# A change to a kernel

A Trainium2 kernel in Tile. Each change is traced through the code before it is run; then its result is given, and at the end why.

## The inputs

From the reference program:

~~~python
kernel_name = 'mk_recurrent_d2_jaxref_r4_4bec4d'
~~~

The reference program's inputs, by name, type and shape:

~~~text
L0_attn_out: float32 [4, 1024, 256]
L0_attn_W_write: float32 [256, 256]
L0_attn_W_read: float32 [256, 256]
L0_attn_W_alpha: float32 [2, 256]
L0_attn_W_beta: float32 [2, 256]
L0_attn_A_log: float32 [2]
L0_attn_dt_bias: float32 [2]
L0_ffn_Wr1: float32 [256, 64]
L0_ffn_br1: float32 [64]
L0_ffn_Wr2: float32 [64, 8]
L0_ffn_br2: float32 [8]
L0_ffn_Ws1: float32 [256, 1024]
L0_ffn_bs1: float32 [1024]
L0_ffn_Ws2: float32 [1024, 256]
L0_ffn_bs2: float32 [256]
L0_ffn_We1: float32 [8, 256, 1024]
L0_ffn_be1: float32 [8, 1024]
L0_ffn_We2: float32 [8, 1024, 256]
L0_ffn_be2: float32 [8, 256]
L1_attn_in_proj_w: float32 [1024, 256]
L1_attn_conv_w: float32 [512, 1, 4]
L1_attn_conv_b: float32 [512]
L1_attn_x_proj_w: float32 [48, 512]
L1_attn_dt_proj_w: float32 [512, 16]
L1_attn_dt_proj_b: float32 [512]
L1_attn_A_log: float32 [512, 16]
L1_attn_D_skip: float32 [512]
L1_attn_out_proj_w: float32 [256, 512]
L1_ffn_w1_w: float32 [1024, 256]
L1_ffn_w1_s: float32 [1024]
L1_ffn_w2_w: float32 [1024, 256]
L1_ffn_w2_s: float32 [1024]
L1_ffn_h1_w: float32 [1024, 1024]
L1_ffn_h1_s: float32 [1024]
L1_ffn_h2_w: float32 [1024, 1024]
L1_ffn_h2_s: float32 [1024]
L1_ffn_w3_w: float32 [256, 1024]
L1_ffn_w3_s: float32 [256]
~~~

## The kernel

This version passes the check below.

~~~python
from contextlib import ExitStack
import concourse.bass as bass
from concourse import mybir
from concourse._compat import with_exitstack
F32 = mybir.dt.float32
AF = mybir.ActivationFunctionType
ALU = mybir.AluOpType
AX = mybir.AxisListType
PSUM = bass.MemoryType.PSUM
DRAM = bass.MemoryType.DRAM
P = 128
B, T, D = 4, 1024, 256
NT = B * T // P
NC = T // P
H = 2
E = 8
FF = 1024
NF = FF // P
DI = 512
NCH = DI // P
NS = 16
BLK = 512
NBLK = B * T // BLK
TPB = BLK // P
LN_EPS = 1e-5
MASKED = -1e30
def rsqrt_cols(nc, pool, out, v, n):
    t = pool.tile([P, n], F32, tag="rsq", name="rsq")
    nc.scalar.activation(t, v, AF.Sqrt)
    nc.vector.reciprocal(out, t)
    nc.vector.tensor_tensor(t, out, out, ALU.mult)
    nc.vector.tensor_tensor(t, t, v, ALU.mult)
    nc.vector.tensor_scalar(t, t, -0.5, 1.5, ALU.mult, ALU.add)
    nc.vector.tensor_tensor(out, out, t, ALU.mult)
def layernorm(nc, pool, x, n):
    st = pool.tile([P, n, 6], F32, tag="lnst", name="lnst")
    mv = pool.tile([P, n, 2], F32, tag="lnmv", name="lnmv")
    ve = pool.tile([P, n], F32, tag="lnve", name="lnve")
    r = pool.tile([P, n], F32, tag="lnr", name="lnr")
    for t in range(n):
        nc.vector.bn_stats(st[:, t, :], x[:, t, :])
        nc.vector.bn_aggr(mv[:, t, :], st[:, t, :])
    nc.vector.tensor_scalar(ve, mv[:, :, 1], LN_EPS, None, ALU.add)
    rsqrt_cols(nc, pool, r, ve, n)
    for t in range(n):
        nc.vector.tensor_scalar(
            x[:, t, :], x[:, t, :], mv[:, t, 0:1], r[:, t : t + 1], ALU.subtract, ALU.mult
        )
def log1p_exp_parts(nc, z, m, u):
    nc.vector.scalar_tensor_tensor(m, z, -1.0, z, ALU.mult, ALU.min)
    nc.scalar.activation(m, m, AF.Exp)
    nc.gpsimd.tensor_scalar(u, m, 1.0, 1.0, ALU.mult, ALU.add)
def softplus_end(nc, out, z, m, u):
    nc.vector.scalar_tensor_tensor(m, u, 1.0, m, ALU.subtract, ALU.subtract)
    nc.scalar.activation(u, u, AF.Ln)
    nc.gpsimd.tensor_tensor(u, u, m, ALU.subtract)
    nc.vector.scalar_tensor_tensor(out, z, 0.0, u, ALU.max, ALU.add)
def over(ap, axis, n):
    ap = ap.unsqueeze(axis)
    shape = list(ap.shape)
    shape[axis] = n
    return ap.to_broadcast(shape)
class Layer0:
    def __init__(self, tc, a, x1d, const, w8):
        self.tc, self.nc, self.a, self.x1d, self.const, self.w8 = tc, tc.nc, a, x1d, const, w8
    def pools(self, ctx):
        tc, nc, a = self.tc, self.nc, self.a
        pool = lambda name, bufs, **k: ctx.enter_context(tc.tile_pool(name=name, bufs=bufs, **k))
        self.keep = keep = pool("keep", 1)
        self.xns = [keep.tile([P, NC, D], F32, tag=f"xns{b}", name="xns") for b in range(B)]
        self.xT = [keep.tile([P, 2, T], F32, tag=f"xT{b}", name="xT") for b in range(B)]
        self.acc = [keep.tile([P, NC, D], F32, tag=f"acc{b}", name="acc") for b in range(B)]
        xr = a["x"].rearrange("b (t p) d -> b p t d", p=P)
        for b in range(B):
            nc.sync.dma_start(out=self.xns[b], in_=xr[b])
        self.wv = keep.tile([P, 2, D + 4], F32, tag="wv", name="wv")
        nc.scalar.dma_start(out=self.wv, in_=a["wv"].rearrange("(c p) e -> p c e", p=P))
        self.wr1 = keep.tile([P, 2, 64], F32, tag="wr1", name="wr1")
        nc.scalar.dma_start(out=self.wr1, in_=a["wr1"].rearrange("(c p) e -> p c e", p=P))
        self.wread = keep.tile([P, 2, D], F32, tag="wread", name="wread")
        nc.scalar.dma_start(out=self.wread, in_=a["wread"].rearrange("(c p) e -> p c e", p=P))
        self.wr2 = keep.tile([64, E + 1], F32, tag="wr2", name="wr2")
        nc.scalar.dma_start(out=self.wr2, in_=a["wr2"])
        self.hb = keep.tile([P, 4 + E], F32, tag="hb", name="hb")
        nc.scalar.dma_start(out=self.hb, in_=a["hb"])
        self.b1 = keep.tile([P, E + 1, NF], F32, tag="b1", name="b1")
        nc.scalar.dma_start(out=self.b1, in_=a["b1"].rearrange("p (e f) -> p e f", f=NF))
        self.b2 = keep.tile([E + 1, D], F32, tag="b2", name="b2")
        nc.scalar.dma_start(out=self.b2, in_=a["b2"])
        self.masks = keep.tile([P, 10, P], F32, tag="masks", name="masks")
        nc.scalar.dma_start(out=self.masks, in_=a["masks"].rearrange("p (m k) -> p m k", k=P))
        self.ones = keep.tile([P, P], F32, tag="ones", name="ones")
        nc.gpsimd.memset(self.ones, 1.0)
        col = lambda n: keep.tile([P, NT, H], F32, tag=n, name="col")
        self.rn, self.beta, self.g, self.cum = col("rn"), col("beta"), col("g"), col("cum")
        self.necum, self.ecum, self.etail, self.etot = (
            col("necum"), col("ecum"), col("etail"), col("etot"),
        )
        self.w9 = keep.tile([P, NT, E + 1], F32, tag="w9", name="w9")
        self.hid = pool("hid", 9)
        self.fin = pool("fin", 2)
        self.psm = pool("psm", 2, space=PSUM)
        self.psa = pool("psa", 4, space=PSUM)
    def ps(self, shape):
        return self.psa.tile(shape, F32, tag="att", name="att")
    def stage_a(self):
        nc, ident = self.nc, self.const["ident"]
        with self.tc.tile_pool(name="sta", bufs=2) as sp, self.tc.tile_pool(name="sta1", bufs=1) as s1:
            ss = s1.tile([P, NT * H], F32, name="ss")
            ab = self.ps([P, NT, 4])
            for b in range(B):
                x, xT = self.xns[b], self.xT[b]
                layernorm(nc, sp, x, NC)
                sq = sp.tile([P, NC * H, P], F32, tag="sq", name="sq")
                xh = x.rearrange("p t (h k) -> p (t h) k", h=H)
                nc.gpsimd.tensor_tensor(sq, xh, xh, ALU.mult)
                nc.vector.tensor_reduce(ss[:, b * NC * H : (b + 1) * NC * H], sq, AX.X, ALU.add)
                for t in range(0, NC, 2):
                    pt = self.ps([P, 2, 2 * P])
                    for d in range(2):
                        for k in range(2):
                            nc.tensor.transpose(
                                pt[:, d, bass.ts(k, P)], x[:, t + k, bass.ts(d, P)], ident
                            )
                    nc.scalar.copy(xT[:, :, bass.ds(t * P, 2 * P)], pt)
                for t in range(NC):
                    for d in range(2):
                        nc.tensor.matmul(
                            out=ab[:, b * NC + t, :], lhsT=xT[:, d, bass.ts(t, P)],
                            rhs=self.wv[:, d, D : D + 4], start=d == 0, stop=d == 1,
                        )
            nc.vector.tensor_scalar(ss, ss, 1e-24, None, ALU.max)
            rsqrt_cols(nc, sp, self.rn.rearrange("p t h -> p (t h)"), ss, NT * H)
            nc.scalar.activation(self.beta, ab[:, :, 0:2], AF.Sigmoid)
            z = s1.tile([P, NT, H], F32, name="z")
            nc.vector.tensor_tensor(z, ab[:, :, 2:4], over(self.hb[:, 0:2], 1, NT), ALU.add)
            m = s1.tile([P, NT, H], F32, name="m")
            u = s1.tile([P, NT, H], F32, name="u")
            log1p_exp_parts(nc, z, m, u)
            softplus_end(nc, z, z, m, u)
            na = s1.tile([P, H], F32, name="na")
            nc.scalar.activation(na, self.hb[:, 2:4], AF.Exp)
            nc.vector.tensor_scalar(na, na, -1.0, None, ALU.mult)
            nc.vector.tensor_tensor(self.g, z, over(na, 1, NT), ALU.mult)
            gf = self.g.rearrange("p t h -> p (t h)")
            cs = self.ps([P, 2, NT * H])
            nc.tensor.matmul(out=cs[:, 0, :], lhsT=self.masks[:, 0, :], rhs=gf, start=True, stop=True)
            nc.tensor.matmul(out=cs[:, 1, :], lhsT=self.ones, rhs=gf, start=True, stop=True)
            flat = lambda c: c.rearrange("p t h -> p (t h)")
            nc.vector.tensor_copy(flat(self.cum), cs[:, 0, :])
            nc.vector.tensor_tensor(flat(self.etail), cs[:, 1, :], flat(self.cum), ALU.subtract)
            nc.scalar.activation(self.etail, self.etail, AF.Exp)
            nc.scalar.activation(flat(self.etot), cs[:, 1, :], AF.Exp)
            nc.scalar.activation(self.ecum, self.cum, AF.Exp)
            nc.vector.tensor_scalar(self.necum, self.ecum, -1.0, None, ALU.mult)
            lg = self.ps([P, NT, E])
            for k in range(NBLK):
                b, t0 = divmod(k * TPB, NC)
                hp = self.ps([64, BLK])
                for d in range(2):
                    nc.tensor.matmul(
                        out=hp, lhsT=self.wr1[:, d, :], rhs=self.xT[b][:, d, bass.ds(t0 * P, BLK)],
                        start=d == 0, stop=d == 1,
                    )
                hr = sp.tile([64, BLK], F32, tag="hr", name="hr")
                nc.vector.tensor_scalar(hr, hp, self.wr2[:, E : E + 1], 0.0, ALU.add, ALU.max)
                for t in range(TPB):
                    nc.tensor.matmul(
                        out=lg[:, k * TPB + t, :], lhsT=hr[:, bass.ts(t, P)], rhs=self.wr2[:, 0:E],
                        start=True, stop=True,
                    )
            gt = s1.tile([P, NT, E], F32, name="gt")
            r = s1.tile([P, NT], F32, name="r")
            nc.vector.tensor_tensor(gt, lg, over(self.hb[:, 4 : 4 + E], 1, NT), ALU.add)
            nc.vector.tensor_reduce(r, gt, AX.X, ALU.max)
            nc.vector.tensor_tensor(gt, gt, over(r, 2, E), ALU.subtract)
            nc.scalar.activation(gt, gt, AF.Exp)
            nc.vector.tensor_reduce(r, gt, AX.X, ALU.add)
            nc.vector.reciprocal(r, r)
            nc.vector.tensor_tensor(gt, gt, over(r, 2, E), ALU.mult)
            cnt = s1.tile([P, NT, E], F32, name="cnt")
            lt = self.masks[:, 9, 0 : E * E].rearrange("p (i j) -> p i j", j=E)
            for b in range(B):
                gb = gt[:, bass.ts(b, NC), :]
                gj, gi = over(gb, 2, E), over(gb, 3, E)
                above = sp.tile([P, NC, E, E], F32, tag="above", name="above")
                tied = sp.tile([P, NC, E, E], F32, tag="tied", name="tied")
                nc.vector.tensor_tensor(above, gj, gi, ALU.is_gt)
                nc.vector.tensor_tensor(tied, gj, gi, ALU.is_equal)
                nc.vector.tensor_tensor(tied, tied, over(lt, 1, NC), ALU.mult)
                nc.vector.tensor_tensor(above, above, tied, ALU.add)
                nc.vector.tensor_reduce(cnt[:, bass.ts(b, NC), :], above, AX.X, ALU.add)
            nc.vector.tensor_scalar(cnt, cnt, 1.5, None, ALU.is_lt)
            nc.scalar.activation(gt, gt, AF.Exp, scale=0.5)
            nc.vector.tensor_tensor(gt, gt, cnt, ALU.mult)
            nc.vector.tensor_reduce(r, gt, AX.X, ALU.add)
            nc.vector.reciprocal(r, r)
            nc.gpsimd.memset(self.w9, 1.0)
            nc.vector.tensor_tensor(self.w9[:, :, 0:E], gt, over(r, 2, E), ALU.mult)
    def delta_pools(self, ctx):
        pool = lambda name, bufs: ctx.enter_context(self.tc.tile_pool(name=name, bufs=bufs))
        self.d1, self.d2, self.d3 = pool("d1", 1), pool("d2", 2), pool("d3", 3)
        self.carry, self.S = [None] * B, [None] * B
    def delta(self, b, c):
        nc, ident = self.nc, self.const["ident"]
        d1, d2, d3 = self.d1, self.d2, self.d3
        t = b * NC + c
        x = self.xns[b][:, c, :]
        sc = lambda col, h: col[:, t, h : h + 1]
        both = lambda m: over(m, 1, H)
        rk = d2.tile([P, 2 * H, P], F32, tag="rk", name="rk")
        for h in range(H):
            nc.vector.tensor_scalar(rk[:, h, :], x[:, bass.ts(h, P)], sc(self.rn, h), None, ALU.mult)
            nc.vector.tensor_scalar(rk[:, H + h, :], rk[:, h, :], sc(self.ecum, h), None, ALU.mult)
        kT = d3.tile([P, H, P + 1], F32, tag="kT", name="kT")
        if c == 0:
            nc.gpsimd.memset(kT[:, :, 0:1], 0.0)
        else:
            nc.gpsimd.tensor_copy(kT[:, :, 0:1], self.carry[b])
        pt = self.ps([P, 2 * H, P])
        for i in range(2 * H):
            nc.tensor.transpose(pt[:, i, :], rk[:, i, :], ident)
        nc.vector.tensor_copy(kT[:, :, 1 : P + 1], pt[:, 0:H, :])
        rkdT = d3.tile([P, H, P], F32, tag="rkdT", name="rkdT")
        nc.scalar.copy(rkdT, pt[:, H:, :])
        self.carry[b] = d2.tile([P, H, 1], F32, tag=f"carry{b}", name="carry")
        nc.gpsimd.tensor_copy(self.carry[b], kT[:, :, P : P + 1])
        pw = self.ps([P, H, P])
        for h in range(H):
            nc.tensor.transpose(pw[:, h, :], kT[:, h, 0:P], ident)
        wkp = d3.tile([P, H, P], F32, tag="wkp", name="wkp")
        for h in range(H):
            nc.scalar.activation(wkp[:, h, :], pw[:, h, :], AF.Copy, scale=sc(self.etail, h))
        tg = d2.tile([P, H, P], F32, tag="tg", name="tg")
        for h in range(H):
            nc.gpsimd.tensor_scalar(
                tg[:, h, :], self.masks[:, 0, :], sc(self.g, h), 1.0, ALU.mult, ALU.mult
            )
        pc = self.ps([P, H, P])
        nc.tensor.matmul(out=pc, lhsT=self.ones, rhs=tg, start=True, stop=True)
        dec = d2.tile([P, H, P], F32, tag="dec", name="dec")
        for h in range(H):
            nc.vector.scalar_tensor_tensor(
                dec[:, h, :], pc[:, h, :], sc(self.cum, h), self.masks[:, 1, :], ALU.subtract, ALU.min
            )
        nc.scalar.activation(dec, dec, AF.Exp)
        pg = self.ps([P, H, P + 1])
        for h in range(H):
            nc.tensor.matmul(out=pg[:, h, :], lhsT=kT[:, h, 0:P], rhs=kT[:, h, :], start=True, stop=True)
        KT = d2.tile([P, H, P], F32, tag="KT", name="KT")
        for h in range(H):
            nc.vector.scalar_tensor_tensor(
                KT[:, h, :], pg[:, h, 0:P], sc(self.beta, h), dec[:, h, :], ALU.mult, ALU.mult
            )
        IT = d3.tile([P, H, P], F32, tag="IT", name="IT")
        nc.vector.tensor_tensor(IT, pg[:, :, 1 : P + 1], dec, ALU.mult)
        xy = d2.tile([P, 2 * H, P], F32, tag="xy", name="xy")
        low = d2.tile([P, H, P], F32, tag="low", name="low")
        nc.gpsimd.tensor_tensor(low, KT, both(self.masks[:, 8, :]), ALU.mult)
        nc.gpsimd.tensor_tensor(xy[:, H:, :], both(ident), low, ALU.subtract)
        px = self.ps([P, H, P])
        for h in range(H):
            nc.tensor.transpose(px[:, h, :], low[:, h, :], ident)
        nc.vector.tensor_tensor(xy[:, 0:H, :], both(ident), px, ALU.subtract)
        for lev in range(2, 8):
            last = lev == 7
            pk = self.ps([P, H, P])
            for h in range(H):
                nc.tensor.matmul(out=pk[:, h, :], lhsT=KT[:, h, :], rhs=xy[:, h, :], start=True, stop=True)
            low = d2.tile([P, H, P], F32, tag="low", name="low")
            nc.vector.tensor_tensor(low, pk, both(self.masks[:, lev, :]), ALU.mult)
            pp = self.ps([P, 2 * H, P])
            for h in range(H):
                if not last:
                    nc.tensor.matmul(
                        out=pp[:, h, :], lhsT=xy[:, H + h, :], rhs=low[:, h, :], start=True, stop=True
                    )
                nc.tensor.matmul(
                    out=pp[:, H + h, :], lhsT=low[:, h, :], rhs=xy[:, H + h, :], start=True, stop=True
                )
            k0 = H if last else 0
            nc.vector.tensor_tensor(xy[:, k0:, :], xy[:, k0:, :], pp[:, k0:, :], ALU.subtract)
        pv = self.ps([P, D])
        for d in range(2):
            nc.tensor.matmul(
                out=pv, lhsT=self.xT[b][:, d, bass.ts(c, P)], rhs=self.wv[:, d, 0:D],
                start=d == 0, stop=d == 1,
            )
        v = d2.tile([P, H, P], F32, tag="v", name="v")
        nc.scalar.copy(v.rearrange("p h k -> p (h k)"), pv)
        S = self.S[b]
        if c > 0:
            pr = self.ps([P, H, P])
            for h in range(H):
                nc.tensor.matmul(out=pr[:, h, :], lhsT=kT[:, h, 0:P], rhs=S[:, h, :], start=True, stop=True)
            for h in range(H):
                nc.vector.scalar_tensor_tensor(
                    v[:, h, :], pr[:, h, :], sc(self.necum, h), v[:, h, :], ALU.mult, ALU.add
                )
        pn = self.ps([P, H, P])
        for h in range(H):
            nc.tensor.matmul(out=pn[:, h, :], lhsT=xy[:, H + h, :], rhs=v[:, h, :], start=True, stop=True)
        vn = d2.tile([P, H, P], F32, tag="vn", name="vn")
        for h in range(H):
            nc.scalar.activation(vn[:, h, :], pn[:, h, :], AF.Copy, scale=sc(self.beta, h))
        po = self.ps([P, H, P])
        for h in range(H):
            if c > 0:
                nc.tensor.matmul(out=po[:, h, :], lhsT=S[:, h, :], rhs=rkdT[:, h, :], start=True, stop=False)
            nc.tensor.matmul(out=po[:, h, :], lhsT=vn[:, h, :], rhs=IT[:, h, :], start=c == 0, stop=True)
        oT = d2.tile([P, H, P], F32, tag="oT", name="oT")
        nc.scalar.copy(oT, po)
        pq = self.ps([P, D])
        for h in range(H):
            nc.tensor.matmul(
                out=pq, lhsT=oT[:, h, :], rhs=self.wread[:, h, :], start=h == 0, stop=h == H - 1
            )
        nc.vector.tensor_tensor(x, pq, x, ALU.add)
        if c < NC - 1:
            pu = self.ps([P, H, P])
            for h in range(H):
                nc.tensor.matmul(out=pu[:, h, :], lhsT=wkp[:, h, :], rhs=vn[:, h, :], start=True, stop=True)
            if c == 0:
                self.S[b] = d1.tile([P, H, P], F32, tag=f"S{b}", name="S")
                nc.vector.tensor_copy(self.S[b], pu)
            else:
                for h in range(H):
                    nc.vector.scalar_tensor_tensor(
                        S[:, h, :], S[:, h, :], sc(self.etot, h), pu[:, h, :], ALU.mult, ALU.add
                    )
    def experts(self):
        nc = self.nc
        for e in range(E + 1):
            w1 = self.w8.tile([P, 2, FF], F32, tag="w8", name="w1")
            nc.sync.dma_start(out=w1, in_=self.a["w1"][e].rearrange("(c p) f -> p c f", p=P))
            w2 = self.w8.tile([P, NF, D], F32, tag="w8", name="w2")
            nc.sync.dma_start(out=w2, in_=self.a["w2"][e].rearrange("(f p) d -> p f d", p=P))
            for k in range(NBLK):
                b, t0 = divmod(k * TPB, NC)
                hs = []
                for f in range(NF):
                    ph = self.psm.tile([P, BLK], F32, tag="ph", name="ph")
                    for d in range(2):
                        nc.tensor.matmul(
                            out=ph, lhsT=w1[:, d, bass.ts(f, P)],
                            rhs=self.xT[b][:, d, bass.ds(t0 * P, BLK)], start=d == 0, stop=d == 1,
                        )
                    hf = self.hid.tile([P, BLK], F32, tag="hf", name="hf")
                    nc.scalar.activation(hf, ph, AF.Silu, bias=self.b1[:, e, f : f + 1])
                    hs.append(hf)
                for tt in range(TPB):
                    t = t0 + tt
                    po = self.psm.tile([P, D], F32, tag="po", name="po")
                    for f in range(NF):
                        nc.tensor.matmul(
                            out=po, lhsT=hs[f][:, bass.ts(tt, P)], rhs=w2[:, f, :],
                            start=f == 0, stop=f == NF - 1 and e < E,
                        )
                    acc, wt = self.acc[b][:, t, :], self.w9[:, b * NC + t, :]
                    if e == 0:
                        nc.vector.tensor_scalar(acc, po, wt[:, 0:1], None, ALU.mult)
                    elif e < E:
                        nc.vector.scalar_tensor_tensor(acc, po, wt[:, e : e + 1], acc, ALU.mult, ALU.add)
                    else:
                        self.finish(b, t, po, acc, wt)
    def finish(self, b, t, po, acc, wt):
        nc, fin = self.nc, self.fin
        pw = self.psm.tile([P, BLK], F32, tag="ph", name="pw")
        nc.tensor.transpose(pw[0 : E + 1, 0:P], wt, self.const["ident"])
        wT = fin.tile([E + 1, P], F32, tag="wT", name="wT")
        nc.vector.tensor_copy(wT, pw[0 : E + 1, 0:P])
        nc.tensor.matmul(out=po, lhsT=wT, rhs=self.b2, start=False, stop=True)
        xt = fin.tile([P, D], F32, tag="xt", name="xt")
        nc.sync.dma_start(out=xt, in_=self.a["x"][b, bass.ts(t, P), :])
        nc.vector.tensor_tensor(acc, po, acc, ALU.add)
        nc.scalar.activation(acc, acc, AF.Silu)
        nc.gpsimd.tensor_tensor(acc, acc, self.xns[b][:, t, :], ALU.mult)
        nc.gpsimd.tensor_tensor(xt, xt, acc, ALU.add)
        nc.sync.dma_start(out=self.x1d[bass.ds(b * T + t * P, P), :], in_=xt)
class Layer1:
    def __init__(self, tc, a, x1d, out, const, w8):
        self.tc, self.nc, self.a, self.x1d, self.out, self.const, self.w8 = (
            tc, tc.nc, a, x1d, out, const, w8,
        )
    def pools(self, ctx):
        tc, nc, a = self.tc, self.nc, self.a
        pool = lambda name, bufs, **k: ctx.enter_context(tc.tile_pool(name=name, bufs=bufs, **k))
        w8 = lambda name, shape: self.w8.tile(shape, F32, tag="w8", name=name)
        self.inp = w8("inp", [P, 2, 2 * DI])
        nc.sync.dma_start(out=self.inp, in_=a["inp"].rearrange("(c p) e -> p c e", p=P))
        self.w1 = w8("l1w1", [P, 2, FF])
        nc.sync.dma_start(out=self.w1, in_=a["f1"].rearrange("(c p) e -> p c e", p=P))
        self.keep = keep = pool("keep1", 1)
        ld = lambda name, shape, src: (
            (t := keep.tile(shape, F32, tag=name, name="ld")), nc.scalar.dma_start(out=t, in_=src)
        )[0]
        self.par = ld("par", [P, 124], a["par"])
        self.xp = ld("xp", [P, NCH, 48], a["xp"].rearrange("(c p) o -> p c o", p=P))
        self.dtp = ld("dtp", [NS, DI], a["dtp"])
        self.op = ld("op", [P, NCH, D], a["op"].rearrange("(c p) o -> p c o", p=P))
        self.w3s = ld("w3s", [P, D], a["w3s"])
        self.w2 = w8("l1w2", [P, 2, FF])
        nc.sync.dma_start(out=self.w2, in_=a["f2"].rearrange("(c p) e -> p c e", p=P))
        self.h1 = keep.tile([P, NF, FF], F32, tag="h1", name="h1")
        self.h2 = keep.tile([P, NF, FF], F32, tag="h2", name="h2")
        for w, n in ((self.h1, "h1"), (self.h2, "h2")):
            src = a[n].rearrange("(c p) e -> p c e", p=P)
            for q in range(0, NF, 2):
                nc.sync.dma_start(out=w[:, q : q + 2, :], in_=src[:, q : q + 2, :])
        self.w3 = w8("l1w3", [P, NF, D])
        nc.sync.dma_start(out=self.w3, in_=a["f3"].rearrange("(c p) e -> p c e", p=P))
        par = self.par
        self.cw = par[:, 0:16].rearrange("p (c k) -> p c k", k=4)
        self.cb, self.dtb, self.ds = par[:, 16:20], par[:, 20:24], par[:, 24:28]
        self.na = keep.tile([P, NCH, NS], F32, tag="na", name="na")
        nc.scalar.activation(self.na.rearrange("p c s -> p (c s)"), par[:, 28:92], AF.Exp)
        nc.vector.tensor_scalar(self.na, self.na, -1.0, None, ALU.mult)
        self.sc = par[:, 92:124].rearrange("p (m f) -> p m f", f=NF)
        self.hist = keep.tile([P, NCH, 3], F32, tag="hist", name="hist")
        self.state = keep.tile([P, NCH, NS], F32, tag="state", name="state")
        self.act = pool("act", 2 * NF)
        self.m1, self.m2, self.s6 = pool("m1", 1), pool("m2", 2), pool("s6", 6)
        self.psf = pool("psf", 5, space=PSUM)
        self.psx = pool("psx", 3, space=PSUM)
        self.rows = pool("rows", 2, space=DRAM)
    def mamba(self, k):
        nc, ident = self.nc, self.const["ident"]
        m1, m2 = self.m1, self.m2
        first = k % (T // BLK) == 0
        px = lambda shape: self.psx.tile(shape, F32, tag="px", name="px")
        x = m1.tile([P, TPB, D], F32, tag="x1", name="x1")
        nc.sync.dma_start(
            out=x, in_=self.x1d[bass.ts(k, BLK), :].rearrange("(t p) d -> p t d", p=P)
        )
        layernorm(nc, m2, x, TPB)
        xT = m2.tile([P, 2, BLK], F32, tag="xT1", name="xT1")
        for t in range(0, TPB, 2):
            pt = px([P, 2, 2 * P])
            for d in range(2):
                for i in range(2):
                    nc.tensor.transpose(pt[:, d, bass.ts(i, P)], x[:, t + i, bass.ts(d, P)], ident)
            nc.scalar.copy(xT[:, :, bass.ds(t * P, 2 * P)], pt)
        def in_proj(c):
            pp = px([P, BLK])
            for d in range(2):
                nc.tensor.matmul(
                    out=pp, lhsT=self.inp[:, d, bass.ts(c, P)], rhs=xT[:, d, :], start=d == 0, stop=d == 1
                )
            return pp
        y = m1.tile([P, NCH, BLK], F32, tag="y", name="y")
        for c in range(NCH):
            xc = m2.tile([P, BLK + 3], F32, tag="a", name="xc")
            if first:
                nc.gpsimd.memset(xc[:, 0:3], 0.0)
            else:
                nc.gpsimd.tensor_copy(xc[:, 0:3], self.hist[:, c, :])
            nc.scalar.copy(xc[:, 3:], in_proj(c))
            if first:
                nc.gpsimd.tensor_copy(self.hist[:, c, :], xc[:, BLK:])
            cv = y[:, c, :]
            nc.vector.tensor_scalar(cv, xc[:, 0:BLK], self.cw[:, c, 0:1], None, ALU.mult)
            for i in range(1, 4):
                nc.vector.scalar_tensor_tensor(
                    cv, xc[:, i : i + BLK], self.cw[:, c, i : i + 1], cv, ALU.mult, ALU.add
                )
            nc.scalar.activation(cv, cv, AF.Silu, bias=self.cb[:, c : c + 1])
        pd = px([48, BLK])
        for c in range(NCH):
            nc.tensor.matmul(out=pd, lhsT=self.xp[:, c, :], rhs=y[:, c, :], start=c == 0, stop=c == NCH - 1)
        xd = m1.tile([48, BLK], F32, tag="xd", name="xd")
        nc.scalar.copy(xd, pd)
        xdd = self.rows.tile([48, BLK], F32, tag="xdd", name="xdd")
        nc.sync.dma_start(out=xdd, in_=xd)
        bcr = xdd[NS : 3 * NS, :].rearrange("(two s) n -> s two n", s=NS)
        dt = m1.tile([P, NCH, BLK], F32, tag="dt", name="dt")
        dtx = m1.tile([P, NCH, BLK], F32, tag="dtx", name="dtx")
        for c in range(NCH):
            pz = px([P, BLK])
            nc.tensor.matmul(out=pz, lhsT=self.dtp[:, bass.ts(c, P)], rhs=xd[0:NS, :], start=True, stop=True)
            nc.scalar.activation(dt[:, c, :], pz, AF.Identity, bias=self.dtb[:, c : c + 1])
            m = m2.tile([P, BLK], F32, tag="a", name="spm")
            u = m2.tile([P, BLK], F32, tag="u", name="spu")
            log1p_exp_parts(nc, dt[:, c, :], m, u)
            softplus_end(nc, dt[:, c, :], dt[:, c, :], m, u)
            nc.gpsimd.tensor_tensor(dtx[:, c, :], dt[:, c, :], y[:, c, :], ALU.mult)
            nc.gpsimd.tensor_scalar(y[:, c, :], y[:, c, :], self.ds[:, c : c + 1], 1.0, ALU.mult, ALU.mult)
        for s in range(NS):
            bc = m2.tile([P, 2, BLK], F32, tag="bc", name="bc")
            nc.sync.dma_start(out=bc, in_=bcr[s].partition_broadcast(P))
            for c in range(NCH):
                a = m2.tile([P, BLK], F32, tag="a", name="a")
                nc.scalar.activation(a, dt[:, c, :], AF.Exp, scale=self.na[:, c, s : s + 1])
                u = m2.tile([P, BLK], F32, tag="u", name="u")
                nc.vector.tensor_tensor(u, dtx[:, c, :], bc[:, 0, :], ALU.mult)
                h = m2.tile([P, BLK], F32, tag="h", name="h")
                init = 0.0 if first else self.state[:, c, s : s + 1]
                nc.vector.tensor_tensor_scan(h, a, u, init, ALU.mult, ALU.add)
                if first:
                    nc.gpsimd.tensor_copy(self.state[:, c, s : s + 1], h[:, BLK - 1 : BLK])
                nc.vector.tensor_tensor(u, h, bc[:, 1, :], ALU.mult)
                nc.gpsimd.tensor_tensor(y[:, c, :], y[:, c, :], u, ALU.add)
        for c in range(NCH):
            sz = m2.tile([P, BLK], F32, tag="h", name="sz")
            nc.scalar.activation(sz, in_proj(NCH + c), AF.Silu)
            nc.gpsimd.tensor_tensor(y[:, c, :], y[:, c, :], sz, ALU.mult)
        s1 = []
        for t in range(TPB):
            pp = px([P, D])
            for c in range(NCH):
                nc.tensor.matmul(
                    out=pp, lhsT=y[:, c, bass.ts(t, P)], rhs=self.op[:, c, :], start=c == 0, stop=c == NCH - 1
                )
            st = self.s6.tile([P, D], F32, tag="s1", name="s1")
            nc.scalar.copy(st, pp)
            s1.append(st)
        return xT, s1
    def wide(self, w, rhs, f):
        p = self.psf.tile([P, BLK], F32, tag="pf", name="pf")
        n = len(rhs)
        for d in range(n):
            self.nc.tensor.matmul(
                out=p, lhsT=w[:, d, bass.ts(f, P)], rhs=rhs[d], start=d == 0, stop=d == n - 1
            )
        return p
    def ffn(self, k, xT, s1):
        nc, m2 = self.nc, self.m2
        act = lambda: self.act.tile([P, BLK], F32, tag="act", name="act")
        xs = [xT[:, d, :] for d in range(2)]
        h = []
        for f in range(NF):
            h.append(act())
            nc.scalar.activation(h[f], self.wide(self.w1, xs, f), AF.Silu, scale=self.sc[:, 0, f : f + 1])
            nc.vector.scalar_tensor_tensor(
                h[f], self.wide(self.w2, xs, f), self.sc[:, 1, f : f + 1], h[f], ALU.mult, ALU.mult
            )
        for i, w in ((2, self.h1), (3, self.h2)):
            nxt = []
            for f in range(NF):
                nxt.append(act())
                nc.scalar.activation(nxt[f], self.wide(w, h, f), AF.Gelu, scale=self.sc[:, i, f : f + 1])
            h = nxt
        for t in range(TPB):
            row = self.x1d[bass.ds(k * BLK + t * P, P), :]
            xt = m2.tile([P, D], F32, tag="xt1", name="xt1")
            nc.sync.dma_start(out=xt, in_=row)
            p = self.psf.tile([P, D], F32, tag="pf", name="po1")
            for f in range(NF):
                nc.tensor.matmul(
                    out=p, lhsT=h[f][:, bass.ts(t, P)], rhs=self.w3[:, f, :], start=f == 0, stop=f == NF - 1
                )
            g = m2.tile([P, D], F32, tag="g1", name="g1")
            nc.vector.tensor_tensor(g, p, self.w3s, ALU.mult)
            nc.scalar.activation(g, g, AF.Silu)
            nc.gpsimd.tensor_tensor(g, g, s1[t], ALU.mult)
            nc.gpsimd.tensor_tensor(xt, xt, g, ALU.add)
            nc.sync.dma_start(out=self.out[bass.ds(k * BLK + t * P, P), :], in_=xt)
@with_exitstack
def two_layers(ctx: ExitStack, tc, a, out, x1_out=None):
    nc = tc.nc
    cpool = ctx.enter_context(tc.tile_pool(name="const", bufs=1))
    w8 = ctx.enter_context(tc.tile_pool(name="w8", bufs=4))
    ident = cpool.tile([P, P], F32, tag="ident", name="ident")
    nc.sync.dma_start(out=ident, in_=a["ident"])
    const = {"ident": ident}
    if x1_out is None:
        dpool = ctx.enter_context(tc.tile_pool(name="scratch", bufs=1, space=DRAM))
        x1d = dpool.tile([B * T, D], F32, tag="x1d", name="x1d")
    else:
        x1d = x1_out
    with ExitStack() as c0:
        l0 = Layer0(tc, a, x1d, const, w8)
        l0.pools(c0)
        l0.stage_a()
        with ExitStack() as cd:
            l0.delta_pools(cd)
            for c in range(NC):
                for b in range(B):
                    l0.delta(b, c)
            l0.experts()
    with ExitStack() as c1:
        l1 = Layer1(tc, a, x1d, out, const, w8)
        l1.pools(c1)
        for k in range(NBLK):
            l1.ffn(k, *l1.mamba(k))
def shape_constants():
    import numpy as np
    i, j = np.arange(P)[:, None], np.arange(P)[None, :]
    m = np.zeros((P, 9, P), np.float32)
    m[:, 0] = i <= j
    m[:, 1] = np.where(j > i, 0.0, MASKED)
    for lev in range(2, 8):
        s = 1 << (lev - 1)
        m[:, lev] = (i // (2 * s) == j // (2 * s)) & (i // s % 2 == 1) & (j // s % 2 == 0)
    first = (j == i + 1) & (i % 2 == 0)
    r = np.arange(E)
    lt = (r[None, :] < r[:, None]).astype(np.float32).reshape(-1)
    return m, first.astype(np.float32), lt
def layout(x):
    import numpy as np
    g = {k: np.asarray(v) for k, v in x.items()}
    l0, f0, l1, f1 = "L0_attn_", "L0_ffn_", "L1_attn_", "L1_ffn_"
    rep = lambda v: np.broadcast_to(v[None, :], (P, v.size))
    cols = lambda v: v.reshape(-1, P).T
    m, first, lt = shape_constants()
    masks = np.concatenate([m[:, 0:8], first[:, None, :], np.zeros((P, 1, P), np.float32)], 1)
    masks[:, 9, : E * E] = lt
    a = {
        "x": g[l0 + "out"],
        "ident": np.eye(P, dtype=np.float32),
        "masks": masks.reshape(P, -1),
        "wv": np.concatenate([g[l0 + "W_write"], g[l0 + "W_beta"], g[l0 + "W_alpha"]]).T,
        "wread": g[l0 + "W_read"].T,
        "hb": np.concatenate(
            [rep(g[l0 + "dt_bias"]), rep(g[l0 + "A_log"]), rep(g[f0 + "br2"])], 1
        ),
        "wr1": g[f0 + "Wr1"],
        "wr2": np.concatenate([g[f0 + "Wr2"], g[f0 + "br1"][:, None]], 1),
        "w1": np.concatenate([g[f0 + "We1"], g[f0 + "Ws1"][None]]),
        "w2": np.concatenate([g[f0 + "We2"], g[f0 + "Ws2"][None]]),
        "b1": cols(np.concatenate([g[f0 + "be1"], g[f0 + "bs1"][None]]).reshape(-1)),
        "b2": np.concatenate([g[f0 + "be2"], g[f0 + "bs2"][None]]),
        "inp": g[l1 + "in_proj_w"].T,
        "xp": g[l1 + "x_proj_w"].T,
        "dtp": g[l1 + "dt_proj_w"].T,
        "op": g[l1 + "out_proj_w"].T,
        "f1": g[f1 + "w1_w"].T,
        "f2": g[f1 + "w2_w"].T,
        "h1": g[f1 + "h1_w"].T,
        "h2": g[f1 + "h2_w"].T,
        "f3": g[f1 + "w3_w"].T,
        "w3s": rep(g[f1 + "w3_s"]),
        "par": np.concatenate(
            [
                g[l1 + "conv_w"].reshape(NCH, P, 4).transpose(1, 0, 2).reshape(P, -1),
                cols(g[l1 + "conv_b"]),
                cols(g[l1 + "dt_proj_b"]),
                cols(g[l1 + "D_skip"]),
                g[l1 + "A_log"].reshape(NCH, P, NS).transpose(1, 0, 2).reshape(P, -1),
                cols(g[f1 + "w1_s"]),
                cols(g[f1 + "w2_s"]),
                cols(g[f1 + "h1_s"]),
                cols(g[f1 + "h2_s"]),
            ],
            1,
        ),
    }
    return {k: np.ascontiguousarray(v) for k, v in a.items()}
def kernel(**inputs):
    import concourse.bacc as bacc
    import concourse.tile as tile
    from concourse.bass_utils import run_bass_kernel_spmd
    nc = bacc.Bacc("TRN2", target_bir_lowering=False, num_devices=1)
    arrays = {f"in_{k}": v for k, v in layout(inputs).items()}
    a = {
        n[3:]: nc.dram_tensor(n, v.shape, mybir.dt.from_np(v.dtype), kind="ExternalInput").ap()
        for n, v in arrays.items()
    }
    out = nc.dram_tensor("out_x", (B * T, D), F32, kind="ExternalOutput").ap()
    with tile.TileContext(nc) as tc:
        two_layers(tc, a, out)
    r = run_bass_kernel_spmd(nc, [arrays], core_ids=[0])
    return r.results[0]["out_x"].reshape(B, T, D)
~~~

## The check

Each version is built for the chip and then run in the instruction-level simulator with its race detector on. The run must end, and the outputs must be finite and agree with the reference within bounds. A version can fail by a data race, a semaphore race, a deadlock, NaN or inf, wrong values, a read of memory that it has not written, or a refusal by the build. The simulator fills memory that was never written with NaN and refuses most reads of bytes that still belong to an earlier tile. Tile gives a tile its slot at its first write; tiles of one tag take their slots in the order in which the code first writes them, while other ready work may be reordered; a deadlock over slots is found when the kernel is built.

## Change 1, to the kernel above

~~~diff
--- before.py
+++ after.py
@@ -420,6 +420,7 @@
         self.state = keep.tile([P, NCH, NS], F32, tag="state", name="state")
         self.act = pool("act", 2 * NF)
         self.m1, self.m2, self.s6 = pool("m1", 1), pool("m2", 2), pool("s6", 6)
+        self.ma, self.mu = pool("ma", 4), pool("mu", 3)
         self.psf = pool("psf", 5, space=PSUM)
         self.psx = pool("psx", 3, space=PSUM)
         self.rows = pool("rows", 2, space=DRAM)
@@ -449,7 +450,7 @@
             return pp
         y = m1.tile([P, NCH, BLK], F32, tag="y", name="y")
         for c in range(NCH):
-            xc = m2.tile([P, BLK + 3], F32, tag="a", name="xc")
+            xc = self.ma.tile([P, BLK + 3], F32, tag="a", name="xc")
             if first:
                 nc.gpsimd.memset(xc[:, 0:3], 0.0)
             else:
@@ -478,8 +479,8 @@
             pz = px([P, BLK])
             nc.tensor.matmul(out=pz, lhsT=self.dtp[:, bass.ts(c, P)], rhs=xd[0:NS, :], start=True, stop=True)
             nc.scalar.activation(dt[:, c, :], pz, AF.Identity, bias=self.dtb[:, c : c + 1])
-            m = m2.tile([P, BLK], F32, tag="a", name="spm")
-            u = m2.tile([P, BLK], F32, tag="u", name="spu")
+            m = self.ma.tile([P, BLK], F32, tag="a", name="spm")
+            u = self.mu.tile([P, BLK], F32, tag="u", name="spu")
             log1p_exp_parts(nc, dt[:, c, :], m, u)
             softplus_end(nc, dt[:, c, :], dt[:, c, :], m, u)
             nc.gpsimd.tensor_tensor(dtx[:, c, :], dt[:, c, :], y[:, c, :], ALU.mult)
@@ -488,19 +489,18 @@
             bc = m2.tile([P, 2, BLK], F32, tag="bc", name="bc")
             nc.sync.dma_start(out=bc, in_=bcr[s].partition_broadcast(P))
             for c in range(NCH):
-                a = m2.tile([P, BLK], F32, tag="a", name="a")
+                a = self.ma.tile([P, BLK], F32, tag="a", name="a")
                 nc.scalar.activation(a, dt[:, c, :], AF.Exp, scale=self.na[:, c, s : s + 1])
-                u = m2.tile([P, BLK], F32, tag="u", name="u")
-                nc.vector.tensor_tensor(u, dtx[:, c, :], bc[:, 0, :], ALU.mult)
-                h = m2.tile([P, BLK], F32, tag="h", name="h")
+                h = self.mu.tile([P, BLK], F32, tag="u", name="h")
+                nc.vector.tensor_tensor(h, dtx[:, c, :], bc[:, 0, :], ALU.mult)
                 init = 0.0 if first else self.state[:, c, s : s + 1]
-                nc.vector.tensor_tensor_scan(h, a, u, init, ALU.mult, ALU.add)
+                nc.vector.tensor_tensor_scan(h, a, h, init, ALU.mult, ALU.add)
                 if first:
                     nc.gpsimd.tensor_copy(self.state[:, c, s : s + 1], h[:, BLK - 1 : BLK])
-                nc.vector.tensor_tensor(u, h, bc[:, 1, :], ALU.mult)
-                nc.gpsimd.tensor_tensor(y[:, c, :], y[:, c, :], u, ALU.add)
+                nc.vector.tensor_tensor(a, h, bc[:, 1, :], ALU.mult)
+                nc.gpsimd.tensor_tensor(y[:, c, :], y[:, c, :], a, ALU.add)
         for c in range(NCH):
-            sz = m2.tile([P, BLK], F32, tag="h", name="sz")
+            sz = self.mu.tile([P, BLK], F32, tag="u", name="sz")
             nc.scalar.activation(sz, in_proj(NCH + c), AF.Silu)
             nc.gpsimd.tensor_tensor(y[:, c, :], y[:, c, :], sz, ALU.mult)
         s1 = []
~~~

### Trace

1. The diff, hunk by hunk.
   - Hunk 1 adds two SBUF pools in `Layer1.pools`, `ma` with 4 bufs and `mu` with 3, placed before the PSUM pools.
   - Hunk 2 moves `xc` (`[P, BLK + 3]`, tag "a") from `m2` to `ma`.
   - Hunk 3 moves `spm` to `ma` tag "a" and `spu` to `mu` tag "u".
   - Hunk 4 moves `a` to `ma`. It drops the separate `u` tile: `h` (tag "u" in `mu`) takes the product, then the scan result in place. The second product goes into `a`, which is added to `y`.
   - The same hunk moves `sz` from tag "h" in `m2` to tag "u" in `mu`. No semaphore, PSUM tile or DRAM index is altered.

2. Do the new pools fit? The changed tags go first, with each tile rounded to 32 bytes per partition. Before, tag a was 2 × 2080 = 4160, u was 2 × 2048 = 4096 and h was 4096, in all 12352. After, `ma` is 4 × 2080 = 8320 and `mu` is 3 × 2048 = 6144, in all 14464. Growth is 2112 bytes, and the total needs forming.

3. The Layer1 total in bytes per partition follows.
   - Outer pools: `ident` 512; `w8` 4 × 8192 = 32768.
   - `keep1`: par 512, xp 768, dtp 2048, op 4096, w3s 1024, h1 32768, h2 32768, na 256, hist 64, state 256, sum 74560.
   - `act`: 16 × 2048 = 32768.
   - `m1`: x1 4096, y 8192, xd 2048, dt 8192, dtx 8192, sum 30720.
   - `m2`, with a, u and h gone: lnst 96, lnmv 32, lnve 32, lnr 32, rsq 32, xT1 4096, bc 4096, xt1 1024, g1 1024, sum 10464, times 2 = 20928.
   - `s6`: 6 × 1024 = 6144. `ma` plus `mu`: 14464.
   - Running sum: 33280, 107840, 140608, 171328, 192256, 198400, 212864.

4. The Trainium skill's SBUF page gives 224 KiB active less 16 KiB of descriptor scratch, about 208 KiB or 212992 bytes. The sum 212864 leaves 128 bytes. Layer0's pools are closed by `with ExitStack() as c0` before `Layer1.pools` runs, so they do not add. The three tags left `m2` entirely: a search for `m2.tile` with tag "a", "u" or "h" finds none remaining in `mamba`, and `ffn` uses only "xt1" and "g1". The total therefore fits by the printed numbers, with a margin so thin that an unseen fixed reservation above 128 bytes would break it.

5. Is the in-place scan sound? The line is `nc.vector.tensor_tensor_scan(h, a, h, init, ALU.mult, ALU.add)`. Output and second input are the same access pattern, `[P, 512]`, starting at the same byte. Element i is read before result i leaves the pipeline, and the recurrence takes the running result, not `h[i-1]` from memory. An overlap hazard described by the Vector page comes from 2-port modes splitting a single source, and this operation has two tensor inputs in SBUF, so that mode is not available. Both inputs start at partition 0, so there is no quadrant mismatch. With a = exp(dt·na) and h = dtx·B, the step gives h[i] = a[i]·h[i-1] + h_in[i], which equals the former result.

6. Does the scan see the finished product? `nc.vector.tensor_tensor(h, dtx[:, c, :], bc[:, 0, :], ALU.mult)` is on the same engine, and a same-engine read after write needs a semaphore. Tile tracks the tile's read-after-write and supplies it. The initial value for a first block is 0.0. For an odd k it is `self.state[:, c, s : s + 1]`, written by the previous block's `gpsimd.tensor_copy`, tracked on `state`.

7. Does anything lose data when `a` is overwritten? The writer is `nc.vector.tensor_tensor(a, h, bc[:, 1, :], ALU.mult)`. The readers of the old `a` are the scan alone, earlier in program order on VectorE, and the write-after-read is tracked. The next reader is `nc.gpsimd.tensor_tensor(y[:, c, :], y[:, c, :], a, ALU.add)`, which waits for that product. The state copy reads `h[:, BLK - 1 : BLK]` after the scan, and nothing writes `h` again before its release. All operands are fp32 in SBUF, legal for both engines.

8. Slots by hand, s = 0, first block. Before the loop over s, tag a has had 4 `xc` and 4 `spm`, and tag u has had 4 `spu`. Counting from a free ring, pair (s=0,c=0) takes ma slot 0 and mu slot 0, c=1 takes 1 and 1, c=2 takes 2 and 2, c=3 takes ma 3 and mu 0. That last `h` waits for the product and the state copy of c=0. Then s=1,c=0 takes ma 0, waiting for the gpsimd add of s=0,c=0. A middle trip, s=8,c=0, is pair 32: ma 32 mod 4 = 0, freed by pair 28, and mu 32 mod 3 = 2, freed by pair 29. The last, pair 63, takes ma 3 and mu 0, freed by pairs 59 and 60.

9. Can those waits form a cycle? Pair i's `a` needs pair i−4 complete, and its `h` needs pair i−3's product and copy. Neither reaches a later pair. `bc` for s needs the last product of s−2, also earlier. In the softplus part, `spm` c needs an older tag-a release and `spu` c an older tag-u release, if any. No tile of either tag is held while more than its bufs of the same tag are requested. The order is strictly forward.

10. `sz` takes tag "u" after pair 63, at ring index 64, slot 1, freed by pair 61. Its activation reads the PSUM tile from `in_proj(NCH + c)`, whose matmuls read `inp` and `xT` only, not `sz`. The gpsimd multiply of `y` follows the last add of `y` through the tracked access, so the skip term plus state sum is complete.

11. `xc` in the new pool: columns 0:3 come from memset or `hist`, and 3: from the scalar copy, all 515 before the convolution reads them. When a 512-wide `a` reuses the slot, it writes all 512 columns with the Exp before the scan reads them, so old bytes are not read. `hist` reads `xc[:, BLK:]`, 3 columns, written by the copy.

12. Weighing: arithmetic is unchanged element by element, slot waits point backwards, and every new read has a full writer. The riskiest new access is the aliased scan, closed by its identical access patterns and the tracked product before it. The leading remaining risk is a build refusal over space, with 212864 of 212992 bytes. The forecast is a pass.

Verdict before the run: it passes the check (chance of passing: 86 in 100).

### Result

The version was refused by the build.

~~~text
ValueError: Not enough space for pool "mu" with 6 kb per partition, max_allocated=0 in MemoryType.SB. There was 5.96875 kb per partition left
  Pool allocated at kernel.py:387
  line 660, in kernel: two_layers(tc, a, out)
~~~

## Trying a fix

The message says that pool "mu" asks for 6 kb and 5.96875 kb is left, so 6144 bytes against 6112: 32 bytes short. The request is three slots of 2048, made by `pool("mu", 3)`, the line that set off the refusal. Step 4's sum leaves 6272 before "mu", so 160 bytes more are taken than it counted, likely by a fixed reservation. A repair can free at least 32 bytes per partition among the open pools. Fewer slots in `ma` or `mu` would shrink what the change adds. In `layernorm` the tile `ve` only holds column 1 of `mv` plus `LN_EPS`, and that column is read nowhere else. Adding in place drops tag "lnve" from `m2`: 32 bytes in each of two slots, 64 in all. `psf` and `psx` lie in PSUM and `rows` in DRAM, so no later SBUF pool needs room.

~~~diff
--- before.py
+++ after.py
@@ -36,10 +36,10 @@
     st = pool.tile([P, n, 6], F32, tag="lnst", name="lnst")
     mv = pool.tile([P, n, 2], F32, tag="lnmv", name="lnmv")
-    ve = pool.tile([P, n], F32, tag="lnve", name="lnve")
+    ve = mv[:, :, 1]
     r = pool.tile([P, n], F32, tag="lnr", name="lnr")
     for t in range(n):
         nc.vector.bn_stats(st[:, t, :], x[:, t, :])
         nc.vector.bn_aggr(mv[:, t, :], st[:, t, :])
-    nc.vector.tensor_scalar(ve, mv[:, :, 1], LN_EPS, None, ALU.add)
+    nc.vector.tensor_scalar(ve, ve, LN_EPS, None, ALU.add)
     rsqrt_cols(nc, pool, r, ve, n)
     for t in range(n):
~~~

With 64 bytes freed before "mu", 6176 stand against 6144, a margin of 32. The values are unchanged: `rsqrt_cols` reads the same numbers through a step of two, and the mean in column 0 is untouched. Layer0 shrinks by the same tag. The new accesses are tracked on `mv`, whose last use already came later. What remains is a fault that the refusal hid, chiefly in the in-place scan or the slot order; both look sound. Chance of passing: 89 in 100.

The patched version passed the check.

The run confirms that dropping tag "lnve" frees enough for "mu", and that the in-place scan and the slot order pass as well; it was not run on a chip. The patch cures the shortage and gives up nothing of the change: `ma` keeps 4 slots and `mu` 3. The owner of the 160 bytes stays a guess, as the try's "likely" says. Trimming any other SBUF pool that is open when "mu" is made by 32 bytes is another place to mend.

## Why change 1 failed

The deciding rule is that a pool must fit in what the pools open beside it leave. It comes from the message, since the figure on the Trainium skill's SBUF page, about 208 KiB, would alone have admitted the pool.

Before the change tags a, u and h took 12352 bytes in `m2`, and the message's figure puts the room then left at 2080 bytes. `ma` and `mu` ask for 2112 bytes more than those tags took, so the growth passes that room by 32.

On a chip. The build refuses this version, so no program exists and nothing reaches a chip.

The trace in hindsight. Step 4 went wrong. The additions of step 3 recount correctly to 212864, but step 4 closed with "The total therefore fits by the printed numbers" on a margin of 128 bytes. The limit it used is one the SBUF page marks as approximate. It took for granted that nothing beyond the printed tiles and the 16 KiB scratch occupies the partition, while naming the very case that breaks it. Step 12 ranked refusal over space as the leading risk and still forecast a pass.

The printed shapes gave a total 128 bytes under an approximate limit, which called for low confidence. The exact 160 bytes could not be read there.

Step 8 numbers `mu` slots "from a free ring", although the four `spu` tiles come first. Its `mu` slot numbers are shifted by one, and so is the slot 1 that step 10 gives to `sz`, while the distances between pairs hold. The patched version passed with the scan and the slot counts unaltered, which agrees with steps 5 and 9.

To carry over. When tiles move into deeper pools in a nearly full SBUF, add up every pool in bytes, and treat a margin of about a hundred bytes under the approximate 208 KiB as a likely refusal. Here 160 bytes beyond the printed tiles were already gone.
